# A change to a kernel

A Trainium2 kernel in Tile. Each change is traced through the code before it is run; then its result is given, and at the end why.

## The inputs

The reference program's inputs, by name, type and shape:

~~~text
x: float32 [8, 256, 320]
ctx_2048: float32 [8, 256, 512]
fside_S_0: float32 [256]
L0_xattn_Wq: float32 [320, 320]
L0_xattn_Wk: float32 [320, 512]
L0_xattn_Wv: float32 [320, 512]
L0_xattn_Wk_ip: float32 [320, 512]
L0_xattn_Wv_ip: float32 [320, 512]
L0_xattn_Wo: float32 [320, 320]
L0_xattn_bo: float32 [320]
L1_xattn_W_q: float32 [320, 320]
L1_xattn_W_k: float32 [512, 320]
L1_xattn_W_v: float32 [512, 320]
L1_xattn_W_k_ip: float32 [512, 320]
L1_xattn_W_v_ip: float32 [512, 320]
L1_xattn_W_out: float32 [320, 320]
L1_xattn_b_out: float32 [320]
~~~

## The kernel

This version passes the check below.

~~~python
from contextlib import ExitStack
import concourse.bass as bass
import concourse.tile as tile
from concourse import mybir
from concourse.masks import make_identity
from concourse._compat import with_exitstack
F32 = mybir.dt.float32
AF = mybir.ActivationFunctionType
ALU = mybir.AluOpType
AX = mybir.AxisListType
P = 128
B, S, C = 8, 256, 320
T, E = 256, 512
H, D = 20, 16
NE = E // P
CH = (0, 128, 192)
NC = len(CH)
HEADS = ((0, 8), (0, 8), (4, 8))
NH = S // P
NPAIR = H // 2
UNITS = NH * NPAIR
TXT0 = 77
TXT1 = 252
NIP = T - TXT1
TC1 = TXT1 // 2
SCALE = 0.25
SEM_SCALE = 0.5
EPS2 = 1e-24
WV = D + NIP
WG = TXT1 + 2 * WV
LAG = 3
@with_exitstack
def kernel_body(
    ctx: ExitStack,
    tc: tile.TileContext,
    x: bass.AP,
    xT: bass.AP,
    enc: bass.AP,
    encT: bass.AP,
    mask: bass.AP,
    WqT: bass.AP,
    WkT: bass.AP,
    WvT: bass.AP,
    WkipT: bass.AP,
    WvipT: bass.AP,
    WoT: bass.AP,
    bo: bass.AP,
    Wq1: bass.AP,
    Wk1: bass.AP,
    Wv1: bass.AP,
    Wkip1: bass.AP,
    Wvip1: bass.AP,
    Wo1: bass.AP,
    bo1: bass.AP,
    out: bass.AP,
):
    nc = tc.nc
    const = ctx.enter_context(tc.tile_pool(name="const", bufs=1))
    io = ctx.enter_context(tc.tile_pool(name="io", bufs=2))
    bp = ctx.enter_context(tc.tile_pool(name="bp", bufs=2))
    work = ctx.enter_context(tc.tile_pool(name="work", bufs=3))
    small = ctx.enter_context(tc.tile_pool(name="small", bufs=2))
    PS = bass.MemoryType.PSUM
    ps_sc = ctx.enter_context(tc.tile_pool(name="ps_sc", bufs=2, space=PS))
    ps_mm = ctx.enter_context(tc.tile_pool(name="ps_mm", bufs=2, space=PS))
    ps_y = ctx.enter_context(tc.tile_pool(name="ps_y", bufs=3, space=PS))
    ps_n = ctx.enter_context(tc.tile_pool(name="ps_n", bufs=1, space=PS))
    def mm_tile(name):
        return ps_mm.tile([P, 512], F32, tag="mm", name=name)
    def bc(ap, shape):
        return ap.to_broadcast(shape)
    def load_c(name, w, eng):
        t = const.tile([P, NC, C], F32, tag=name, name=name)
        nc.gpsimd.memset(t[0:64, 2, :], 0.0)
        eng.dma_start(out=t[:, 0:2, :], in_=w[0:256, :].rearrange("(m p) c -> p m c", p=P))
        eng.dma_start(out=t[64:128, 2, :], in_=w[256:320, :])
        return t
    def load_e(name, w, eng, pool=const, tag=None):
        t = pool.tile([P, NE, C], F32, tag=tag or name, name=name)
        eng.dma_start(out=t, in_=w.rearrange("(k p) c -> p k c", p=P))
        return t
    def load_batch(b):
        r = {}
        r["xT"] = io.tile([P, NC, S], F32, tag="xT", name=f"xT_{b}", bufs=1)
        nc.sync.dma_start(
            out=r["xT"][:, 0:2, :], in_=xT[b, 0:256, :].rearrange("(m p) s -> p m s", p=P)
        )
        nc.sync.dma_start(out=r["xT"][:, 2, :], in_=xT[b, CH[2] :, :])
        r["encT"] = io.tile([P, NE, T], F32, tag="encT", name=f"encT_{b}")
        nc.sync.dma_start(out=r["encT"], in_=encT[b].rearrange("(k p) t -> p k t", p=P))
        r["x"] = io.tile([P, NH, C], F32, tag="x", name=f"x_{b}", bufs=1)
        nc.sync.dma_start(out=r["x"], in_=x[b].rearrange("(n p) c -> p n c", p=P))
        return r
    bat = {}
    wq = load_c("wq", WqT, nc.scalar)
    bat[0] = load_batch(0)
    wk = load_e("wk", WkT, nc.scalar)
    wkip = load_e("wkip", WkipT, nc.scalar)
    wv = load_e("wv", WvT, nc.scalar)
    wvip = load_e("wvip", WvipT, nc.scalar)
    wo = load_c("wo", WoT, nc.scalar)
    bo_b = const.tile([P, C], F32, tag="bo_b", name="bo_b")
    nc.scalar.dma_start(out=bo_b, in_=bo.partition_broadcast(P))
    ident = const.tile([P, P], F32, tag="ident", name="ident")
    make_identity(nc, ident)
    def band(t, parts, n, step):
        nc.gpsimd.memset(t, 1.0)
        nc.gpsimd.affine_select(
            out=t, in_=t, compare_op=ALU.is_ge, fill=0.0, base=0,
            pattern=[[-step, n]], channel_multiplier=1,
        )
        nc.gpsimd.affine_select(
            out=t, in_=t, compare_op=ALU.is_ge, fill=0.0, base=step - 1,
            pattern=[[step, n]], channel_multiplier=-1,
        )
    head_m = const.tile([P, 8], F32, tag="head_m", name="head_m")
    band(head_m, P, 8, D)
    tok_m = const.tile([P, 2], F32, tag="tok_m", name="tok_m")
    nc.gpsimd.memset(tok_m, 1.0)
    nc.gpsimd.affine_select(
        out=tok_m[:, 0:1], in_=tok_m[:, 0:1], compare_op=ALU.is_ge, fill=0.0,
        base=TXT0 - 1, pattern=[[0, 1]], channel_multiplier=-1,
    )
    nc.gpsimd.affine_select(
        out=tok_m[:, 1:2], in_=tok_m[:, 1:2], compare_op=ALU.is_ge, fill=0.0,
        base=-TXT0, pattern=[[0, 1]], channel_multiplier=1,
    )
    hn_m = const.tile([H * NIP, H], F32, tag="hn_m", name="hn_m")
    band(hn_m, H * NIP, H, NIP)
    wk1 = load_e("wk1", Wk1, nc.gpsimd)
    wv1 = load_e("wv1", Wv1, nc.gpsimd)
    wkip1 = load_e("wkip1", Wkip1, nc.gpsimd, bp, "gv0")
    wvip1 = load_e("wvip1", Wvip1, nc.gpsimd, bp, "gv1")
    wq1 = load_c("wq1", Wq1, nc.gpsimd)
    wo1 = load_c("wo1", Wo1, nc.gpsimd)
    bo1_b = const.tile([P, C], F32, tag="bo1_b", name="bo1_b")
    nc.gpsimd.dma_start(out=bo1_b, in_=bo1.partition_broadcast(P))
    msk = const.tile([P, NH], F32, tag="msk", name="msk")
    nc.gpsimd.dma_start(
        out=msk, in_=mask.rearrange("(n p) -> p n", p=P), allow_slow_non_contiguous=True
    )
    ip_sb = const.tile([B * NIP, E], F32, tag="ip_sb", name="ip_sb")
    for b in range(B):
        nc.gpsimd.dma_start(out=ip_sb[b * NIP : (b + 1) * NIP, :], in_=enc[b, TXT1:T, :])
    NB = B * NIP
    ipnT = const.tile([P, NE, NB], F32, tag="ipnT", name="ipnT")
    kipA = const.tile([P, NC, NB], F32, tag="kipA", name="kipA")
    vipA = const.tile([NB, C], F32, tag="vipA", name="vipA")
    def image_tokens():
        ipT = work.tile([P, NE, NB], F32, tag="aT", name="ipT", bufs=2)
        ps = mm_tile("ps_ipT")
        for k in range(NE):
            nc.tensor.transpose(
                ps[:, k * NB : (k + 1) * NB], ip_sb[:, k * P : (k + 1) * P], ident[:NB, :NB]
            )
        nc.vector.tensor_copy(ipT.rearrange("p k n -> p (k n)"), ps[:, : NE * NB])
        ps = mm_tile("ps_kip")
        for m, c0 in enumerate(CH):
            for k in range(NE):
                nc.tensor.matmul(
                    ps[:, m * NB : (m + 1) * NB],
                    wkip1[:, k, c0 : c0 + P],
                    ipT[:, k, :],
                    start=(k == 0),
                    stop=(k == NE - 1),
                )
        nc.vector.tensor_copy(kipA.rearrange("p m n -> p (m n)"), ps[:, : NC * NB])
        ps = mm_tile("ps_vip")
        project_rows(ps[:NB, :C], lambda k: ipT[:, k, :], wvip1)
        nc.vector.tensor_copy(vipA, ps[:NB, :C])
        sq = work.tile([NB, E], F32, tag="e", name="ip_sq", bufs=4)
        rn = small.tile([NB, 1], F32, tag="ip_rn", name="ip_rn", bufs=1)
        nc.scalar.activation(sq, ip_sb, AF.Square, accum_out=rn)
        nc.vector.tensor_scalar_max(rn, rn, EPS2)
        nc.scalar.activation(rn, rn, AF.Sqrt)
        nc.vector.reciprocal(rn, rn)
        nc.vector.tensor_scalar_mul(sq, ip_sb, rn)
        ps = mm_tile("ps_ip")
        for k in range(NE):
            nc.tensor.transpose(
                ps[:, k * NB : (k + 1) * NB], sq[:, k * P : (k + 1) * P], ident[:NB, :NB]
            )
        nc.vector.tensor_copy(ipnT.rearrange("p k n -> p (k n)"), ps[:, : NE * NB])
    def project_q(dst, src, w, name):
        for ms in ((0, 1), (2,)):
            ps = mm_tile(f"{name}_{ms[0]}")
            for n, m in enumerate(ms):
                for i in range(NC):
                    nc.tensor.matmul(
                        ps[:, n * S : (n + 1) * S],
                        w[:, i, CH[m] : CH[m] + P],
                        src[:, i, :],
                        start=(i == 0),
                        stop=(i == NC - 1),
                    )
            nc.vector.tensor_scalar_mul(
                dst[:, ms[0] : ms[-1] + 1, :].rearrange("p m s -> p (m s)"),
                ps[:, : len(ms) * S],
                SCALE,
            )
    def project_k(kT, encT_b, parts, name):
        for m, c0 in enumerate(CH):
            ps = mm_tile(f"{name}_{m}")
            for w, t0, t1 in parts:
                for k in range(NE):
                    nc.tensor.matmul(
                        ps[:, t0:t1],
                        w[:, k, c0 : c0 + P],
                        encT_b[:, k, t0:t1],
                        start=(k == 0),
                        stop=(k == NE - 1),
                    )
            nc.vector.tensor_copy(kT[:, m, :], ps[:, : kT.shape[2]])
    def project_rows(ps, lhsT, w):
        for k in range(NE):
            nc.tensor.matmul(ps, lhsT(k), w[:, k, :], start=(k == 0), stop=(k == NE - 1))
    def transposed(src, dst, name):
        ps = mm_tile(f"{name}_ps")
        for m, c0 in enumerate(CH):
            nc.tensor.transpose(ps[:, m * P : (m + 1) * P], src[:, c0 : c0 + P], ident)
        nc.vector.tensor_copy(dst, ps[:, : NC * P].rearrange("p (m s) -> p m s", m=NC))
    def project_out(attn, w, resid, dst, name):
        aT = work.tile([P, NC, P], F32, tag="aT", name=f"{name}_aT", bufs=2)
        transposed(attn, aT, f"{name}_aT")
        ps = mm_tile(f"{name}_o")
        for m in range(NC):
            nc.tensor.matmul(
                ps[:, :C], aT[:, m, :], w[:, m, :], start=(m == 0), stop=(m == NC - 1)
            )
        nc.vector.tensor_tensor(dst, ps[:, :C], resid, ALU.add)
    def scores(qT, kT, half, g, width, name):
        m, j = (g // 4, 2 * (g % 4)) if g < 8 else (2, 2 * (g - 6))
        qz = work.tile([P, 2, P], F32, tag="qz", name=f"{name}_qz")
        nc.gpsimd.tensor_tensor(
            qz,
            bc(qT[:, m, half * P : (half + 1) * P].unsqueeze(1), [P, 2, P]),
            bc(head_m[:, j : j + 2].unsqueeze(2), [P, 2, P]),
            ALU.mult,
        )
        sc = ps_sc.tile([P, 2, width], F32, tag="sc", name=name)
        for i in range(2):
            nc.tensor.matmul(sc[:, i, :], qz[:, i, :], kT[:, m, :], start=True, stop=True)
        return sc
    def transposed_probs(e, tn, name):
        ps = mm_tile(f"{name}_ps")
        v = ps.rearrange("p (a c s) -> p a c s", a=2, c=2)
        for a in range(2):
            for c in range(2):
                nc.tensor.transpose(v[:tn, a, c, :], e[:, a, c * tn : (c + 1) * tn], ident)
        et = work.tile([P, 2, 2, P], F32, tag="et", name=name)
        nc.vector.tensor_copy(et[:tn].rearrange("p a c s -> p (a c s)"), ps[:tn, :])
        return et
    def l0_prep(b):
        r = bat[b]
        r["q"] = bp.tile([P, NC, S], F32, tag="q0", name=f"q0_{b}")
        project_q(r["q"], r["xT"], wq, f"q0_{b}")
        r["k"] = bp.tile([P, NC, T], F32, tag="k0", name=f"k0_{b}")
        project_k(r["k"], r["encT"], [(wk, 0, TXT0), (wkip, TXT0, T)], f"k0_{b}")
        r["va"] = bp.tile([P, H, 2, D], F32, tag="va", name=f"va_{b}")
        for a, w in enumerate((wv, wvip)):
            ps = mm_tile(f"va_{b}_{a}")
            project_rows(ps[:, :C], lambda k: r["encT"][:, k, 0:P], w)
            nc.vector.tensor_scalar_mul(
                r["va"][:, :, a, :],
                ps[:, :C].rearrange("p (h d) -> p h d", d=D),
                tok_m[:, a : a + 1],
            )
        r["vb"] = bp.tile([P, C], F32, tag="vb", name=f"vb_{b}")
        ps = mm_tile(f"vb_{b}")
        project_rows(ps[:, :C], lambda k: r["encT"][:, k, P:T], wvip)
        nc.scalar.copy(r["vb"], ps[:, :C])
        for half in range(NH):
            nc.gpsimd.tensor_tensor(r["x"][:, half, :], r["x"][:, half, :], bo_b, ALU.add)
        r["x1"] = bp.tile([P, NH, C], F32, tag="x1", name=f"x1_{b}")
    def l0_unit(b, half, g):
        r = bat[b]
        if g == 0:
            r["attn"] = work.tile([P, C], F32, tag="attn0", name=f"attn0_{b}_{half}", bufs=2)
        if g % 5 == 0:
            r["den"] = small.tile([P, 10, 2], F32, tag="den0", name=f"den0_{b}_{half}_{g}")
            r["num"] = ps_n.tile([P, 10, 2, D], F32, tag="n0", name=f"n0_{b}_{half}_{g}")
        sc = scores(r["q"], r["k"], half, g, T, f"sc0_{b}_{half}_{g}")
        nmx = small.tile([P, 2, 2], F32, tag="nmx0", name=f"nmx0_{b}_{half}_{g}", bufs=4)
        span = ((0, TXT0), (TXT0, T))
        for a, (t0, t1) in enumerate(span):
            nc.vector.tensor_reduce(nmx[:, :, a], sc[:, :, t0:t1], AX.X, ALU.max, negate=True)
        e = work.tile([P, 2, T], F32, tag="e", name=f"e0_{b}_{half}_{g}", bufs=4)
        j0 = 2 * (g % 5)
        for i in range(2):
            for a, (t0, t1) in enumerate(span):
                nc.scalar.activation(
                    e[:, i, t0:t1],
                    sc[:, i, t0:t1],
                    AF.Exp,
                    bias=nmx[:, i, a : a + 1],
                    accum_out=r["den"][:, j0 + i, a : a + 1],
                )
        et = transposed_probs(e, P, f"et0_{b}_{half}_{g}")
        for i in range(2):
            h = 2 * g + i
            nc.tensor.matmul(
                r["num"][:, j0 + i, :, :].rearrange("p a d -> p (a d)"),
                et[:, i, 0, :],
                r["va"][:, h, :, :].rearrange("p a d -> p (a d)"),
                start=True,
                stop=False,
            )
            nc.tensor.matmul(
                r["num"][:, j0 + i, 1, :],
                et[:, i, 1, :],
                r["vb"][:, h * D : (h + 1) * D],
                start=False,
                stop=True,
            )
        if g % 5 == 4:
            rden = small.tile([P, 10, 2], F32, tag="rden0", name=f"rden0_{b}_{half}_{g}")
            nc.vector.reciprocal(rden, r["den"])
            o = work.tile([P, 10, 2, D], F32, tag="o0", name=f"o0_{b}_{half}_{g}", bufs=2)
            nc.vector.tensor_tensor(
                o, r["num"], bc(rden.unsqueeze(3), [P, 10, 2, D]), ALU.mult
            )
            c0 = (g // 5) * 10 * D
            nc.gpsimd.tensor_tensor(
                r["attn"][:, c0 : c0 + 10 * D].rearrange("p (h d) -> p h d", d=D),
                o[:, :, 0, :],
                o[:, :, 1, :],
                ALU.add,
            )
        if g == NPAIR - 1:
            project_out(r["attn"], wo, r["x"][:, half, :], r["x1"][:, half, :], f"p0_{b}_{half}")
    def l1_kv(b):
        r = bat[b]
        encT_b = r["encT"]
        r["k1"] = bp.tile([P, NC, TXT1], F32, tag="k1", name=f"k1_{b}")
        project_k(r["k1"], encT_b, [(wk1, 0, TXT1)], f"k1_{b}")
        r["gv"] = [
            bp.tile([TC1, NPAIR, WG], F32, tag=f"gv{c}", name=f"gv{c}_{b}") for c in range(2)
        ]
        for c, gv in enumerate(r["gv"]):
            cols = slice(c * TC1, (c + 1) * TC1)
            ps = mm_tile(f"g{c}_{b}")
            for k in range(NE):
                nc.tensor.matmul(
                    ps[:TC1, :TXT1],
                    encT_b[:, k, cols],
                    encT_b[:, k, 0:TXT1],
                    start=(k == 0),
                    stop=(k == NE - 1),
                )
            for a in range(2):
                nc.scalar.mul(
                    gv[:, 0, WV + a * TC1 : WV + (a + 1) * TC1],
                    ps[:TC1, a * TC1 : (a + 1) * TC1],
                    1.0 if a == c else 2.0,
                )
            g0 = gv[:, 0, WV : WV + TXT1]
            nc.gpsimd.tensor_copy(
                gv[:, 1:, WV : WV + TXT1], bc(g0.unsqueeze(1), [TC1, NPAIR - 1, TXT1])
            )
            ps = mm_tile(f"v1_{b}_{c}")
            project_rows(ps[:TC1, :C], lambda k: encT_b[:, k, cols], wv1)
            for k in range(NE):
                nc.tensor.matmul(
                    ps[:TC1, C : C + NIP],
                    encT_b[:, k, cols],
                    ipnT[:, k, b * NIP : (b + 1) * NIP],
                    start=(k == 0),
                    stop=(k == NE - 1),
                )
            v = ps[:TC1, :C].rearrange("p (g a d) -> p g a d", a=2, d=D)
            for a, c0 in enumerate((0, WV + TXT1)):
                nc.scalar.copy(gv[:, :, c0 : c0 + D], v[:, :, a, :])
                nc.vector.tensor_copy(
                    gv[:, :, c0 + D : c0 + WV],
                    bc(ps[:TC1, C : C + NIP].unsqueeze(1), [TC1, NPAIR, NIP]),
                )
        ips = slice(b * NIP, (b + 1) * NIP)
        r["kip"] = bp.tile([P, NC, 8, NIP], F32, tag="kip", name=f"kip_{b}")
        for m in range(NC):
            nc.vector.tensor_tensor(
                r["kip"][:, m, :, :],
                bc(kipA[:, m, ips].unsqueeze(1), [P, 8, NIP]),
                bc(head_m.unsqueeze(2), [P, 8, NIP]),
                ALU.mult,
            )
        pick = bp.tile([NB, H, NIP], F32, tag="pick", name=f"pick_{b}", bufs=1)
        nc.gpsimd.tensor_copy(pick, bc(ident[:NB, ips].unsqueeze(1), [NB, H, NIP]))
        ps = mm_tile(f"vip_{b}")
        nc.tensor.matmul(
            ps[: H * NIP, :C], pick.rearrange("p h n -> p (h n)"), vipA, start=True, stop=True
        )
        r["vip"] = bp.tile([H * NIP, H, D], F32, tag="vip", name=f"vip_{b}")
        nc.vector.tensor_tensor(
            r["vip"],
            ps[: H * NIP, :C].rearrange("p (h d) -> p h d", d=D),
            bc(hn_m.unsqueeze(2), [H * NIP, H, D]),
            ALU.mult,
        )
    def l1_q(b):
        r = bat[b]
        x1T = bp.tile([P, NC, S], F32, tag="x1T", name=f"x1T_{b}", bufs=1)
        for half in range(NH):
            cols = slice(half * P, (half + 1) * P)
            transposed(r["x1"][:, half, :], x1T[:, :, cols], f"x1T_{b}_{half}")
        r["q1"] = bp.tile([P, NC, S], F32, tag="q1", name=f"q1_{b}")
        project_q(r["q1"], x1T, wq1, f"q1_{b}")
        for half in range(NH):
            nc.gpsimd.tensor_tensor(r["x1"][:, half, :], r["x1"][:, half, :], bo1_b, ALU.add)
        r["den1"] = small.tile([P, NH, H], F32, tag="den1", name=f"den1_{b}")
        r["n2"] = small.tile([P, NH, H], F32, tag="n2", name=f"n2_{b}")
        r["num1"] = bp.tile([P, NH, H, WV], F32, tag="num1", name=f"num1_{b}")
        r["aip"] = bp.tile([P, NH, H * NIP], F32, tag="aip", name=f"aip_{b}")
        ps = mm_tile(f"aip_{b}")
        for half in range(NH):
            for m, (j0, j1) in enumerate(HEADS):
                n = (j1 - j0) * NIP
                c0 = half * H * NIP + m * 8 * NIP
                nc.tensor.matmul(
                    ps[:, c0 : c0 + n],
                    r["q1"][:, m, half * P : (half + 1) * P],
                    r["kip"][:, m, j0:j1, :].rearrange("p h n -> p (h n)"),
                    start=True,
                    stop=True,
                )
        nc.vector.tensor_copy(r["aip"].rearrange("p n w -> p (n w)"), ps[:, : NH * H * NIP])
    def l1_unit(b, half, g):
        r = bat[b]
        sc = scores(r["q1"], r["k1"], half, g, TXT1, f"sc1_{b}_{half}_{g}")
        nmx = small.tile([P, 2], F32, tag="nmx1", name=f"nmx1_{b}_{half}_{g}", bufs=4)
        nc.vector.tensor_reduce(nmx, sc, AX.X, ALU.max, negate=True)
        e = work.tile([P, 2, TXT1], F32, tag="e", name=f"e1_{b}_{half}_{g}", bufs=4)
        for i in range(2):
            h = 2 * g + i
            nc.scalar.activation(
                e[:, i, :],
                sc[:, i, :],
                AF.Exp,
                bias=nmx[:, i : i + 1],
                accum_out=r["den1"][:, half, h : h + 1],
            )
        et = transposed_probs(e, TC1, f"et1_{b}_{half}_{g}")
        for i in range(2):
            h = 2 * g + i
            y = ps_y.tile([P, TXT1 + WV], F32, tag="y", name=f"y_{b}_{half}_{h}")
            full = slice(0, WV + TXT1) if i == 0 else slice(WV, WG)
            part = slice(0, WV + TC1) if i == 0 else slice(WV + TC1, WG)
            into = slice(0, WV + TC1) if i == 0 else slice(TC1, TXT1 + WV)
            g0 = WV if i == 0 else 0
            v0 = 0 if i == 0 else TXT1
            nc.tensor.matmul(
                y, et[:TC1, i, 1 - i, :], r["gv"][1 - i][:, g, full], start=True, stop=False
            )
            nc.tensor.matmul(
                y[:, into], et[:TC1, i, i, :], r["gv"][i][:, g, part], start=False, stop=True
            )
            ye = work.tile([P, TXT1], F32, tag="ye", name=f"ye_{b}_{half}_{h}", bufs=1)
            nc.vector.tensor_tensor_reduce(
                ye, y[:, g0 : g0 + TXT1], e[:, i, :], op0=ALU.mult, op1=ALU.add,
                scale=1.0, scalar=0.0, accum_out=r["n2"][:, half, h : h + 1],
            )
            nc.scalar.copy(r["num1"][:, half, h, :], y[:, v0 : v0 + WV])
    def l1_tail(b):
        r = bat[b]
        N2 = NH * H
        den = r["den1"].rearrange("p n h -> p (n h)")
        n2 = r["n2"].rearrange("p n h -> p (n h)")
        def flat(name):
            return small.tile([P, N2], F32, tag=name, name=f"{name}_{b}", bufs=1)
        def wide(name):
            return small.tile([P, NH, H, NIP], F32, tag=name, name=f"{name}_{b}", bufs=1)
        def by_n(t):
            return bc(t.rearrange("p (n h) -> p n h", n=NH).unsqueeze(3), [P, NH, H, NIP])
        num, aip = r["num1"], r["aip"]
        rden = flat("rden1")
        nc.vector.reciprocal(rden, den)
        nrm = flat("nrm")
        nc.vector.tensor_tensor(nrm, den, den, ALU.mult)
        nc.vector.scalar_tensor_tensor(nrm, nrm, EPS2, n2, ALU.mult, ALU.max)
        nc.scalar.activation(nrm, nrm, AF.Sqrt)
        nc.vector.reciprocal(nrm, nrm)
        fus = wide("fus")
        nc.vector.tensor_tensor(fus, num[:, :, :, D:], by_n(nrm), ALU.mult)
        f2 = fus.rearrange("p n h k -> p n (h k)")
        nc.vector.scalar_tensor_tensor(f2, f2, SEM_SCALE, aip, ALU.mult, ALU.add)
        mx = flat("mx")
        nc.vector.tensor_reduce(
            mx, fus.rearrange("p n h k -> p (n h) k"), AX.X, ALU.max
        )
        nc.vector.tensor_tensor(fus, fus, by_n(mx), ALU.subtract)
        nc.scalar.activation(fus, fus, AF.Exp)
        g = flat("gip")
        nc.vector.tensor_reduce(g, fus.rearrange("p n h k -> p (n h) k"), AX.X, ALU.add)
        nc.vector.reciprocal(g, g)
        for half in range(NH):
            nc.vector.tensor_scalar_mul(
                g[:, half * H : (half + 1) * H],
                g[:, half * H : (half + 1) * H],
                msk[:, half : half + 1],
            )
        nc.vector.tensor_tensor(fus, fus, by_n(g), ALU.mult)
        ps = mm_tile(f"pT_{b}")
        for half in range(NH):
            nc.tensor.transpose(
                ps[: H * NIP, half * P : (half + 1) * P],
                fus[:, half, :, :].rearrange("p h k -> p (h k)"),
                ident,
            )
        pT = small.tile([H * NIP, NH * P], F32, tag="pT", name=f"pT_sb_{b}")
        nc.vector.tensor_copy(pT, ps[: H * NIP, : NH * P])
        for half in range(NH):
            ps = mm_tile(f"ipo_{b}_{half}")
            nc.tensor.matmul(
                ps[:, :C],
                pT[:, half * P : (half + 1) * P],
                r["vip"].rearrange("p h d -> p (h d)"),
                start=True,
                stop=True,
            )
            attn = work.tile([P, C], F32, tag="attn1", name=f"attn1_{b}_{half}", bufs=2)
            nc.vector.tensor_tensor(
                attn.rearrange("p (h d) -> p h d", d=D),
                num[:, half, :, 0:D],
                bc(rden[:, half * H : (half + 1) * H].unsqueeze(2), [P, H, D]),
                ALU.mult,
            )
            nc.vector.tensor_tensor(attn, attn, ps[:, :C], ALU.add)
            osb = work.tile([P, C], F32, tag="osb", name=f"osb_{b}_{half}", bufs=2)
            project_out(attn, wo1, r["x1"][:, half, :], osb, f"p1_{b}_{half}")
            nc.sync.dma_start(out=out[b, half * P : (half + 1) * P, :], in_=osb)
        del bat[b]
    l0_prep(0)
    n_units = B * UNITS
    shift = UNITS + LAG
    for n in range(n_units + shift + 3):
        b, u = divmod(n, UNITS)
        if n < n_units:
            l0_unit(b, u // NPAIR, u % NPAIR)
            if u == 2 and b + 1 < B:
                bat[b + 1] = load_batch(b + 1)
            if u == 8:
                if b == 0:
                    image_tokens()
                l1_kv(b)
            if u == 14 and b + 1 < B:
                l0_prep(b + 1)
        if n >= UNITS and u == 0 and b <= B:
            l1_q(b - 1)
        if shift <= n < n_units + shift:
            b1, u1 = divmod(n - shift, UNITS)
            l1_unit(b1, u1 // NPAIR, u1 % NPAIR)
        b1, u1 = divmod(n - shift - 2, UNITS)
        if n >= shift + 2 and u1 == UNITS - 1:
            l1_tail(b1)
_OUTS = [((B, S, C), "float32")]
def kernel(**inputs):
    import numpy as _np
    import concourse.bacc as _bacc
    import concourse.tile as _tile
    from concourse import mybir as _mybir
    from concourse.bass_utils import run_bass_kernel_spmd as _run
    def get(name):
        return _np.asarray(inputs[name])
    x, enc = get("x"), get("ctx_2048")
    given = {
        "x": x,
        "xT": x.transpose(0, 2, 1),
        "enc": enc,
        "encT": enc.transpose(0, 2, 1),
        "mask": get("fside_S_0"),
        "WqT": get("L0_xattn_Wq").T,
        "WkT": get("L0_xattn_Wk").T,
        "WvT": get("L0_xattn_Wv").T,
        "WkipT": get("L0_xattn_Wk_ip").T,
        "WvipT": get("L0_xattn_Wv_ip").T,
        "WoT": get("L0_xattn_Wo").T,
        "bo": get("L0_xattn_bo"),
        "Wq1": get("L1_xattn_W_q"),
        "Wk1": get("L1_xattn_W_k"),
        "Wv1": get("L1_xattn_W_v"),
        "Wkip1": get("L1_xattn_W_k_ip"),
        "Wvip1": get("L1_xattn_W_v_ip"),
        "Wo1": get("L1_xattn_W_out"),
        "bo1": get("L1_xattn_b_out"),
    }
    nc = _bacc.Bacc("TRN2", target_bir_lowering=False, num_devices=1)
    arrays, args = {}, []
    for name, a in given.items():
        a = _np.ascontiguousarray(a)
        arrays[f"in_{name}_dram"] = a
        args.append(
            nc.dram_tensor(
                f"in_{name}_dram", a.shape, _mybir.dt.from_np(a.dtype), kind="ExternalInput"
            ).ap()
        )
    for i, (shape, dtype) in enumerate(_OUTS):
        dt = _mybir.dt.from_np(_np.dtype(dtype))
        args.append(nc.dram_tensor(f"out_{i}_dram", shape, dt, kind="ExternalOutput").ap())
    with _tile.TileContext(nc) as tc:
        kernel_body(tc, *args)
    r = _run(nc, [arrays], core_ids=[0])
    got = tuple(r.results[0][f"out_{i}_dram"] for i in range(len(_OUTS)))
    return got[0]
~~~

## The check

Each version is built for the chip and then run in the instruction-level simulator with its race detector on. The run must end, and the outputs must be finite and agree with the reference within bounds. A version can fail by a data race, a semaphore race, a deadlock, NaN or inf, wrong values, a read of memory that it has not written, or a refusal by the build. The simulator fills memory that was never written with NaN and refuses most reads of bytes that still belong to an earlier tile. Tile gives a tile its slot at its first write; tiles of one tag take their slots in the order in which the code first writes them, while other ready work may be reordered; a deadlock over slots is found when the kernel is built.

## Change 1, to the kernel above

~~~diff
--- before.py
+++ after.py
@@ -15,10 +15,12 @@
 NE = E // P
 CH = (0, 128, 192)
 NC = len(CH)
+PAIRS = [(m, 8 * m + j, 8 * m + j + 4) for m in range(2) for j in range(4)]
+PAIRS += [(2, 16 + j, 18 + j) for j in range(2)]
 HEADS = ((0, 8), (0, 8), (4, 8))
 NH = S // P
 NPAIR = H // 2
-UNITS = NH * NPAIR
+HP = P // 2
 TXT0 = 77
 TXT1 = 252
 NIP = T - TXT1
@@ -28,7 +30,7 @@
 EPS2 = 1e-24
 WV = D + NIP
 WG = TXT1 + 2 * WV
-LAG = 3
+LAG = 2
 @with_exitstack
 def kernel_body(
     ctx: ExitStack,
@@ -63,21 +65,30 @@
     PS = bass.MemoryType.PSUM
     ps_sc = ctx.enter_context(tc.tile_pool(name="ps_sc", bufs=2, space=PS))
     ps_mm = ctx.enter_context(tc.tile_pool(name="ps_mm", bufs=2, space=PS))
-    ps_y = ctx.enter_context(tc.tile_pool(name="ps_y", bufs=3, space=PS))
-    ps_n = ctx.enter_context(tc.tile_pool(name="ps_n", bufs=1, space=PS))
+    ps_y = ctx.enter_context(tc.tile_pool(name="ps_y", bufs=2, space=PS))
     def mm_tile(name):
         return ps_mm.tile([P, 512], F32, tag="mm", name=name)
     def bc(ap, shape):
         return ap.to_broadcast(shape)
-    def load_c(name, w, eng):
-        t = const.tile([P, NC, C], F32, tag=name, name=name)
+    def load_c(name, w, eng, again=0):
+        t = const.tile([P, NC, C + again], F32, tag=name, name=name)
         nc.gpsimd.memset(t[0:64, 2, :], 0.0)
-        eng.dma_start(out=t[:, 0:2, :], in_=w[0:256, :].rearrange("(m p) c -> p m c", p=P))
-        eng.dma_start(out=t[64:128, 2, :], in_=w[256:320, :])
+        for c0, c1, d0 in ((0, C, 0), (C - again, C, C)):
+            if c0 < c1:
+                to = slice(d0, d0 + c1 - c0)
+                eng.dma_start(
+                    out=t[:, 0:2, to], in_=w[0:256, c0:c1].rearrange("(m p) c -> p m c", p=P)
+                )
+                eng.dma_start(out=t[64:128, 2, to], in_=w[256:320, c0:c1])
         return t
-    def load_e(name, w, eng, pool=const, tag=None):
-        t = pool.tile([P, NE, C], F32, tag=tag or name, name=name)
-        eng.dma_start(out=t, in_=w.rearrange("(k p) c -> p k c", p=P))
+    def load_e(name, w, eng, pool=const, tag=None, again=0):
+        t = pool.tile([P, NE, C + again], F32, tag=tag or name, name=name)
+        for c0, c1, d0 in ((0, C, 0), (C - again, C, C)):
+            if c0 < c1:
+                eng.dma_start(
+                    out=t[:, :, d0 : d0 + c1 - c0],
+                    in_=w[:, c0:c1].rearrange("(k p) c -> p k c", p=P),
+                )
         return t
     def load_batch(b):
         r = {}
@@ -92,10 +103,10 @@
         nc.sync.dma_start(out=r["x"], in_=x[b].rearrange("(n p) c -> p n c", p=P))
         return r
     bat = {}
-    wq = load_c("wq", WqT, nc.scalar)
+    wq = load_c("wq", WqT, nc.scalar, again=HP)
     bat[0] = load_batch(0)
-    wk = load_e("wk", WkT, nc.scalar)
-    wkip = load_e("wkip", WkipT, nc.scalar)
+    wk = load_e("wk", WkT, nc.scalar, again=HP)
+    wkip = load_e("wkip", WkipT, nc.scalar, again=HP)
     wv = load_e("wv", WvT, nc.scalar)
     wvip = load_e("wvip", WvipT, nc.scalar)
     wo = load_c("wo", WoT, nc.scalar)
@@ -115,6 +126,9 @@
         )
     head_m = const.tile([P, 8], F32, tag="head_m", name="head_m")
     band(head_m, P, 8, D)
+    pair_m = const.tile([P, 6], F32, tag="pair_m", name="pair_m")
+    nc.vector.tensor_tensor(pair_m[:, 0:4], head_m[:, 0:4], head_m[:, 4:8], ALU.add)
+    nc.vector.tensor_tensor(pair_m[:, 4:6], head_m[:, 0:2], head_m[:, 6:8], ALU.add)
     tok_m = const.tile([P, 2], F32, tag="tok_m", name="tok_m")
     nc.gpsimd.memset(tok_m, 1.0)
     nc.gpsimd.affine_select(
@@ -127,11 +141,11 @@
     )
     hn_m = const.tile([H * NIP, H], F32, tag="hn_m", name="hn_m")
     band(hn_m, H * NIP, H, NIP)
-    wk1 = load_e("wk1", Wk1, nc.gpsimd)
+    wk1 = load_e("wk1", Wk1, nc.gpsimd, again=HP)
     wv1 = load_e("wv1", Wv1, nc.gpsimd)
-    wkip1 = load_e("wkip1", Wkip1, nc.gpsimd, bp, "gv0")
+    wkip1 = load_e("wkip1", Wkip1, nc.gpsimd, bp, "gv0", HP)
     wvip1 = load_e("wvip1", Wvip1, nc.gpsimd, bp, "gv1")
-    wq1 = load_c("wq1", Wq1, nc.gpsimd)
+    wq1 = load_c("wq1", Wq1, nc.gpsimd, again=HP)
     wo1 = load_c("wo1", Wo1, nc.gpsimd)
     bo1_b = const.tile([P, C], F32, tag="bo1_b", name="bo1_b")
     nc.gpsimd.dma_start(out=bo1_b, in_=bo1.partition_broadcast(P))
@@ -142,6 +156,8 @@
     ip_sb = const.tile([B * NIP, E], F32, tag="ip_sb", name="ip_sb")
     for b in range(B):
         nc.gpsimd.dma_start(out=ip_sb[b * NIP : (b + 1) * NIP, :], in_=enc[b, TXT1:T, :])
+    def columns(w, k, m):
+        return w[:, k, m * P : (m + 1) * P]
     NB = B * NIP
     ipnT = const.tile([P, NE, NB], F32, tag="ipnT", name="ipnT")
     kipA = const.tile([P, NC, NB], F32, tag="kipA", name="kipA")
@@ -155,11 +171,11 @@
             )
         nc.vector.tensor_copy(ipT.rearrange("p k n -> p (k n)"), ps[:, : NE * NB])
         ps = mm_tile("ps_kip")
-        for m, c0 in enumerate(CH):
+        for m in range(NC):
             for k in range(NE):
                 nc.tensor.matmul(
                     ps[:, m * NB : (m + 1) * NB],
-                    wkip1[:, k, c0 : c0 + P],
+                    columns(wkip1, k, m),
                     ipT[:, k, :],
                     start=(k == 0),
                     stop=(k == NE - 1),
@@ -168,7 +184,7 @@
         ps = mm_tile("ps_vip")
         project_rows(ps[:NB, :C], lambda k: ipT[:, k, :], wvip1)
         nc.vector.tensor_copy(vipA, ps[:NB, :C])
-        sq = work.tile([NB, E], F32, tag="e", name="ip_sq", bufs=4)
+        sq = work.tile([NB, E], F32, tag="e", name="ip_sq")
         rn = small.tile([NB, 1], F32, tag="ip_rn", name="ip_rn", bufs=1)
         nc.scalar.activation(sq, ip_sb, AF.Square, accum_out=rn)
         nc.vector.tensor_scalar_max(rn, rn, EPS2)
@@ -188,7 +204,7 @@
                 for i in range(NC):
                     nc.tensor.matmul(
                         ps[:, n * S : (n + 1) * S],
-                        w[:, i, CH[m] : CH[m] + P],
+                        columns(w, i, m),
                         src[:, i, :],
                         start=(i == 0),
                         stop=(i == NC - 1),
@@ -199,13 +215,13 @@
                 SCALE,
             )
     def project_k(kT, encT_b, parts, name):
-        for m, c0 in enumerate(CH):
+        for m in range(NC):
             ps = mm_tile(f"{name}_{m}")
             for w, t0, t1 in parts:
                 for k in range(NE):
                     nc.tensor.matmul(
                         ps[:, t0:t1],
-                        w[:, k, c0 : c0 + P],
+                        columns(w, k, m),
                         encT_b[:, k, t0:t1],
                         start=(k == 0),
                         stop=(k == NE - 1),
@@ -228,27 +244,33 @@
                 ps[:, :C], aT[:, m, :], w[:, m, :], start=(m == 0), stop=(m == NC - 1)
             )
         nc.vector.tensor_tensor(dst, ps[:, :C], resid, ALU.add)
-    def scores(qT, kT, half, g, width, name):
-        m, j = (g // 4, 2 * (g % 4)) if g < 8 else (2, 2 * (g - 6))
-        qz = work.tile([P, 2, P], F32, tag="qz", name=f"{name}_qz")
-        nc.gpsimd.tensor_tensor(
-            qz,
-            bc(qT[:, m, half * P : (half + 1) * P].unsqueeze(1), [P, 2, P]),
-            bc(head_m[:, j : j + 2].unsqueeze(2), [P, 2, P]),
-            ALU.mult,
-        )
-        sc = ps_sc.tile([P, 2, width], F32, tag="sc", name=name)
-        for i in range(2):
-            nc.tensor.matmul(sc[:, i, :], qz[:, i, :], kT[:, m, :], start=True, stop=True)
+    def scores(qT, kT, g, width, name):
+        m = PAIRS[g][0]
+        qz = work.tile([P, S], F32, tag="qz", name=f"{name}_qz")
+        j = g % 4 if m < 2 else g - 4
+        nc.gpsimd.tensor_scalar_mul(qz, qT[:, m, :], pair_m[:, j : j + 1])
+        sc = ps_sc.tile([P, 2, NH, T], F32, tag="sc", name=name)
+        for half in range(NH):
+            for i in range(2):
+                rows = slice(i * HP, (i + 1) * HP)
+                nc.tensor.matmul(
+                    sc[:, i, half, :width],
+                    qz[rows, half * P : (half + 1) * P],
+                    kT[rows, m, :],
+                    start=True,
+                    stop=True,
+                )
         return sc
-    def transposed_probs(e, tn, name):
+    def transposed_probs(e, i, tn, name):
         ps = mm_tile(f"{name}_ps")
-        v = ps.rearrange("p (a c s) -> p a c s", a=2, c=2)
-        for a in range(2):
-            for c in range(2):
-                nc.tensor.transpose(v[:tn, a, c, :], e[:, a, c * tn : (c + 1) * tn], ident)
-        et = work.tile([P, 2, 2, P], F32, tag="et", name=name)
-        nc.vector.tensor_copy(et[:tn].rearrange("p a c s -> p (a c s)"), ps[:tn, :])
+        v = ps.rearrange("p (c n s) -> p c n s", c=2, n=NH)
+        for c in range(2):
+            for half in range(NH):
+                nc.tensor.transpose(
+                    v[:tn, c, half, :], e[:, i, half, c * tn : (c + 1) * tn], ident
+                )
+        et = work.tile([P, 2, NH, P], F32, tag="et", name=name, bufs=5)
+        nc.vector.tensor_copy(et[:tn].rearrange("p c n s -> p (c n s)"), ps[:tn, :])
         return et
     def l0_prep(b):
         r = bat[b]
@@ -272,62 +294,81 @@
         for half in range(NH):
             nc.gpsimd.tensor_tensor(r["x"][:, half, :], r["x"][:, half, :], bo_b, ALU.add)
         r["x1"] = bp.tile([P, NH, C], F32, tag="x1", name=f"x1_{b}")
-    def l0_unit(b, half, g):
-        r = bat[b]
+    def l0_scores(b, g):
+        r = bat[b]
+        r["sc0"] = scores(r["q"], r["k"], g, T, f"sc0_{b}_{g}")
+    def l0_unit(b, g):
+        r = bat[b]
+        m = PAIRS[g][0]
+        g0, gn = 4 * m, (4 if m < 2 else 2)
         if g == 0:
-            r["attn"] = work.tile([P, C], F32, tag="attn0", name=f"attn0_{b}_{half}", bufs=2)
-        if g % 5 == 0:
-            r["den"] = small.tile([P, 10, 2], F32, tag="den0", name=f"den0_{b}_{half}_{g}")
-            r["num"] = ps_n.tile([P, 10, 2, D], F32, tag="n0", name=f"n0_{b}_{half}_{g}")
-        sc = scores(r["q"], r["k"], half, g, T, f"sc0_{b}_{half}_{g}")
-        nmx = small.tile([P, 2, 2], F32, tag="nmx0", name=f"nmx0_{b}_{half}_{g}", bufs=4)
+            r["attn"] = [
+                work.tile([P, C], F32, tag="attn0", name=f"attn0_{b}_{half}", bufs=3)
+                for half in range(NH)
+            ]
+        if g == g0:
+            r["den"] = small.tile([P, NH, 4, 2, 2], F32, tag="den0", name=f"den0_{b}_{g}")
+            r["num"] = work.tile([P, NH, 4, 2, 2, D], F32, tag="num0", name=f"num0_{b}_{g}", bufs=2)
+        sc = r["sc0"]
+        nmx = small.tile([P, 2, NH, 2], F32, tag="nmx0", name=f"nmx0_{b}_{g}", bufs=3)
         span = ((0, TXT0), (TXT0, T))
         for a, (t0, t1) in enumerate(span):
-            nc.vector.tensor_reduce(nmx[:, :, a], sc[:, :, t0:t1], AX.X, ALU.max, negate=True)
-        e = work.tile([P, 2, T], F32, tag="e", name=f"e0_{b}_{half}_{g}", bufs=4)
-        j0 = 2 * (g % 5)
+            nc.vector.tensor_reduce(nmx[:, :, :, a], sc[:, :, :, t0:t1], AX.X, ALU.max, negate=True)
+        e = work.tile([P, 2, NH, T], F32, tag="e", name=f"e0_{b}_{g}")
         for i in range(2):
-            for a, (t0, t1) in enumerate(span):
-                nc.scalar.activation(
-                    e[:, i, t0:t1],
-                    sc[:, i, t0:t1],
-                    AF.Exp,
-                    bias=nmx[:, i, a : a + 1],
-                    accum_out=r["den"][:, j0 + i, a : a + 1],
-                )
-        et = transposed_probs(e, P, f"et0_{b}_{half}_{g}")
+            for half in range(NH):
+                for a, (t0, t1) in enumerate(span):
+                    nc.scalar.activation(
+                        e[:, i, half, t0:t1],
+                        sc[:, i, half, t0:t1],
+                        AF.Exp,
+                        bias=nmx[:, i, half, a : a + 1],
+                        accum_out=r["den"][:, half, g - g0, i, a : a + 1],
+                    )
+        ets = [transposed_probs(e, i, P, f"et0_{b}_{g}_{i}") for i in range(2)]
+        n = ps_y.tile([P, NH, 2, 2, D], F32, tag="y", name=f"n0_{b}_{g}")
         for i in range(2):
-            h = 2 * g + i
-            nc.tensor.matmul(
-                r["num"][:, j0 + i, :, :].rearrange("p a d -> p (a d)"),
-                et[:, i, 0, :],
-                r["va"][:, h, :, :].rearrange("p a d -> p (a d)"),
-                start=True,
-                stop=False,
-            )
-            nc.tensor.matmul(
-                r["num"][:, j0 + i, 1, :],
-                et[:, i, 1, :],
-                r["vb"][:, h * D : (h + 1) * D],
-                start=False,
-                stop=True,
-            )
-        if g % 5 == 4:
-            rden = small.tile([P, 10, 2], F32, tag="rden0", name=f"rden0_{b}_{half}_{g}")
-            nc.vector.reciprocal(rden, r["den"])
-            o = work.tile([P, 10, 2, D], F32, tag="o0", name=f"o0_{b}_{half}_{g}", bufs=2)
-            nc.vector.tensor_tensor(
-                o, r["num"], bc(rden.unsqueeze(3), [P, 10, 2, D]), ALU.mult
-            )
-            c0 = (g // 5) * 10 * D
-            nc.gpsimd.tensor_tensor(
-                r["attn"][:, c0 : c0 + 10 * D].rearrange("p (h d) -> p h d", d=D),
-                o[:, :, 0, :],
-                o[:, :, 1, :],
-                ALU.add,
-            )
+            h = PAIRS[g][1 + i]
+            for half in range(NH):
+                nc.tensor.matmul(
+                    n[:, half, i, :, :].rearrange("p a d -> p (a d)"),
+                    ets[i][:, 0, half, :],
+                    r["va"][:, h, :, :].rearrange("p a d -> p (a d)"),
+                    start=True,
+                    stop=False,
+                )
+                nc.tensor.matmul(
+                    n[:, half, i, 1, :],
+                    ets[i][:, 1, half, :],
+                    r["vb"][:, h * D : (h + 1) * D],
+                    start=False,
+                    stop=True,
+                )
+        nc.scalar.copy(
+            r["num"][:, :, g - g0, :, :, :].rearrange("p n i a d -> p n (i a d)"),
+            n.rearrange("p n i a d -> p n (i a d)"),
+        )
+        if g == g0 + gn - 1:
+            num, den = r["num"], r["den"]
+            rden = small.tile([P, NH, 4, 2, 2], F32, tag="rden0", name=f"rden0_{b}_{g}")
+            for half in range(NH):
+                dv = den[:, half, :gn].rearrange("p g i a -> p (g i a)")
+                rv = rden[:, half, :gn].rearrange("p g i a -> p (g i a)")
+                nv = num[:, half, :gn].rearrange("p g i a d -> p (g i a) d")
+                nc.vector.reciprocal(rv, dv)
+                nc.vector.tensor_tensor(nv, nv, bc(rv.unsqueeze(2), [P, gn * 4, D]), ALU.mult)
+                c0 = m * P
+                at = r["attn"][half][:, c0 : c0 + gn * 2 * D].rearrange(
+                    "p (i j d) -> p j i d", i=2, d=D
+                )
+                nc.gpsimd.tensor_tensor(
+                    at, num[:, half, :gn, :, 0, :], num[:, half, :gn, :, 1, :], ALU.add
+                )
         if g == NPAIR - 1:
-            project_out(r["attn"], wo, r["x"][:, half, :], r["x1"][:, half, :], f"p0_{b}_{half}")
+            for half in range(NH):
+                project_out(
+                    r["attn"][half], wo, r["x"][:, half, :], r["x1"][:, half, :], f"p0_{b}_{half}"
+                )
     def l1_kv(b):
         r = bat[b]
         encT_b = r["encT"]
@@ -367,9 +408,13 @@
                     start=(k == 0),
                     stop=(k == NE - 1),
                 )
-            v = ps[:TC1, :C].rearrange("p (g a d) -> p g a d", a=2, d=D)
+            v = ps[:TC1, 0:256].rearrange("p (m i j d) -> p i m j d", m=2, i=2, d=D)
+            w = ps[:TC1, 256:C].rearrange("p (i j d) -> p i j d", i=2, d=D)
             for a, c0 in enumerate((0, WV + TXT1)):
-                nc.scalar.copy(gv[:, :, c0 : c0 + D], v[:, :, a, :])
+                nc.scalar.copy(
+                    gv[:, 0:8, c0 : c0 + D].rearrange("p (m j) d -> p m j d", m=2), v[:, a]
+                )
+                nc.scalar.copy(gv[:, 8:10, c0 : c0 + D], w[:, a])
                 nc.vector.tensor_copy(
                     gv[:, :, c0 + D : c0 + WV],
                     bc(ps[:TC1, C : C + NIP].unsqueeze(1), [TC1, NPAIR, NIP]),
@@ -423,42 +468,47 @@
                     stop=True,
                 )
         nc.vector.tensor_copy(r["aip"].rearrange("p n w -> p (n w)"), ps[:, : NH * H * NIP])
-    def l1_unit(b, half, g):
-        r = bat[b]
-        sc = scores(r["q1"], r["k1"], half, g, TXT1, f"sc1_{b}_{half}_{g}")
-        nmx = small.tile([P, 2], F32, tag="nmx1", name=f"nmx1_{b}_{half}_{g}", bufs=4)
-        nc.vector.tensor_reduce(nmx, sc, AX.X, ALU.max, negate=True)
-        e = work.tile([P, 2, TXT1], F32, tag="e", name=f"e1_{b}_{half}_{g}", bufs=4)
+    def l1_scores(b, g):
+        r = bat[b]
+        r["sc1"] = scores(r["q1"], r["k1"], g, TXT1, f"sc1_{b}_{g}")
+    def l1_unit(b, g):
+        r = bat[b]
+        sc = r["sc1"]
+        nmx = small.tile([P, 2, NH], F32, tag="nmx1", name=f"nmx1_{b}_{g}", bufs=3)
+        nc.vector.tensor_reduce(nmx, sc[:, :, :, :TXT1], AX.X, ALU.max, negate=True)
+        e = work.tile([P, 2, NH, T], F32, tag="e", name=f"e1_{b}_{g}")
         for i in range(2):
-            h = 2 * g + i
-            nc.scalar.activation(
-                e[:, i, :],
-                sc[:, i, :],
-                AF.Exp,
-                bias=nmx[:, i : i + 1],
-                accum_out=r["den1"][:, half, h : h + 1],
-            )
-        et = transposed_probs(e, TC1, f"et1_{b}_{half}_{g}")
+            h = PAIRS[g][1 + i]
+            for half in range(NH):
+                nc.scalar.activation(
+                    e[:, i, half, :TXT1],
+                    sc[:, i, half, :TXT1],
+                    AF.Exp,
+                    bias=nmx[:, i, half : half + 1],
+                    accum_out=r["den1"][:, half, h : h + 1],
+                )
         for i in range(2):
-            h = 2 * g + i
-            y = ps_y.tile([P, TXT1 + WV], F32, tag="y", name=f"y_{b}_{half}_{h}")
+            h = PAIRS[g][1 + i]
+            et = transposed_probs(e, i, TC1, f"et1_{b}_{g}_{i}")
             full = slice(0, WV + TXT1) if i == 0 else slice(WV, WG)
             part = slice(0, WV + TC1) if i == 0 else slice(WV + TC1, WG)
             into = slice(0, WV + TC1) if i == 0 else slice(TC1, TXT1 + WV)
             g0 = WV if i == 0 else 0
             v0 = 0 if i == 0 else TXT1
-            nc.tensor.matmul(
-                y, et[:TC1, i, 1 - i, :], r["gv"][1 - i][:, g, full], start=True, stop=False
-            )
-            nc.tensor.matmul(
-                y[:, into], et[:TC1, i, i, :], r["gv"][i][:, g, part], start=False, stop=True
-            )
-            ye = work.tile([P, TXT1], F32, tag="ye", name=f"ye_{b}_{half}_{h}", bufs=1)
-            nc.vector.tensor_tensor_reduce(
-                ye, y[:, g0 : g0 + TXT1], e[:, i, :], op0=ALU.mult, op1=ALU.add,
-                scale=1.0, scalar=0.0, accum_out=r["n2"][:, half, h : h + 1],
-            )
-            nc.scalar.copy(r["num1"][:, half, h, :], y[:, v0 : v0 + WV])
+            for half in range(NH):
+                y = ps_y.tile([P, TXT1 + WV], F32, tag="y", name=f"y_{b}_{half}_{h}")
+                nc.tensor.matmul(
+                    y, et[:TC1, 1 - i, half, :], r["gv"][1 - i][:, g, full], start=True, stop=False
+                )
+                nc.tensor.matmul(
+                    y[:, into], et[:TC1, i, half, :], r["gv"][i][:, g, part], start=False, stop=True
+                )
+                ye = work.tile([P, TXT1], F32, tag="ye", name=f"ye_{b}_{half}_{h}", bufs=1)
+                nc.vector.tensor_tensor_reduce(
+                    ye, y[:, g0 : g0 + TXT1], e[:, i, half, :TXT1], op0=ALU.mult, op1=ALU.add,
+                    scale=1.0, scalar=0.0, accum_out=r["n2"][:, half, h : h + 1],
+                )
+                nc.scalar.copy(r["num1"][:, half, h, :], y[:, v0 : v0 + WV])
     def l1_tail(b):
         r = bat[b]
         N2 = NH * H
@@ -529,27 +579,31 @@
             nc.sync.dma_start(out=out[b, half * P : (half + 1) * P, :], in_=osb)
         del bat[b]
     l0_prep(0)
-    n_units = B * UNITS
-    shift = UNITS + LAG
-    for n in range(n_units + shift + 3):
-        b, u = divmod(n, UNITS)
+    n_units = B * NPAIR
+    shift = NPAIR + LAG
+    for n in range(n_units + shift + 2):
+        b, g = divmod(n, NPAIR)
+        b1, g1 = divmod(n - shift, NPAIR)
+        if n >= NPAIR and g == 0 and b <= B:
+            l1_q(b - 1)
         if n < n_units:
-            l0_unit(b, u // NPAIR, u % NPAIR)
-            if u == 2 and b + 1 < B:
+            l0_scores(b, g)
+        if shift <= n < n_units + shift:
+            l1_scores(b1, g1)
+        if n < n_units:
+            l0_unit(b, g)
+            if g == 1 and b + 1 < B:
                 bat[b + 1] = load_batch(b + 1)
-            if u == 8:
+            if g == 4:
                 if b == 0:
                     image_tokens()
                 l1_kv(b)
-            if u == 14 and b + 1 < B:
+            if g == 7 and b + 1 < B:
                 l0_prep(b + 1)
-        if n >= UNITS and u == 0 and b <= B:
-            l1_q(b - 1)
         if shift <= n < n_units + shift:
-            b1, u1 = divmod(n - shift, UNITS)
-            l1_unit(b1, u1 // NPAIR, u1 % NPAIR)
-        b1, u1 = divmod(n - shift - 2, UNITS)
-        if n >= shift + 2 and u1 == UNITS - 1:
+            l1_unit(b1, g1)
+        b1, g1 = divmod(n - shift - 1, NPAIR)
+        if n >= shift + 1 and g1 == NPAIR - 1:
             l1_tail(b1)
 _OUTS = [((B, S, C), "float32")]
 def kernel(**inputs):
~~~

### Trace

1. Hunks in the diff's order.
 - Constants: `PAIRS`, `HP = 64`, `LAG = 2`; `UNITS` goes.
 - PSUM pools: `ps_y` 3 to 2 slots, `ps_n` removed.
 - `load_c`, `load_e`: `again` widens a weight tile to C + 64 columns (wq, wk, wkip, wk1, wkip1, wq1).
 - `pair_m` is new; `columns` replaces the `CH` column slice in the projections.
 - `ip_sq`: tag "e" at the pool default of 3.
 - `scores`: one `qz` [P, 256], K=64 matmuls, `sc` [P, 2, NH, T].
 - `transposed_probs`: per head and both halves, `et` bufs=5.
 - `l0_unit`: both halves, `attn0` bufs=3, `num0` in SBUF, `n` in tag "y", `o0` gone.
 - `l1_kv`: `gv` in pair order. `l1_unit`: both halves, `e` [P, 2, NH, T].
 - Driver: 10 steps per batch, scores issued ahead.

2. PSUM space. `sc` holds 2·2·256·4 = 4096 B, two banks, times 2 slots = 4 banks. "mm" takes 2. "y" takes 2: `n` is 512 B and `y` is (252+20)·4 = 1088 B. The total is 8 of 8 banks, so PSUM fits.

3. Do the K=64 row tiles collide? `sc[:, i, half, :width]` starts at float i·512 + half·256, so i=0 stays in the tile's first bank and i=1 in its second. Rows `i * HP` give row tile 0 for i=0 and 64 for i=1. The Trainium skill's PSUM page warns of different row tiles writing one bank; here each row tile has its own bank. Each matmul is a complete group, so the second `start=True` in a bank clears only bits that no later accumulation needs. Closed by the index `i` standing before `half`.

4. Head mapping. For g=0, m=0: heads 0 and 4; `pair_m[:, 0]` keeps rows 0–15 and 64–79. For g=5, m=1: heads 9 and 13, column 1, rows 16–31 and 80–95. For g=9, m=2, column 5: `head_m[:, 1] + head_m[:, 7]`, rows 16–31 and 112–127. `columns(w, k, 2)` is columns 256–383, which is channels 256–319 twice. Rows 16–31 are head 17 and rows 112–127 are head 19, equal to `PAIRS[9]`. `aip` with HEADS (4, 8) still meets heads 16–19 in rows 64–127. The input side keeps `CH` and the zeroed rows `t[0:64, 2, :]`, whose memset covers the 64 extra columns too.

5. Are the extra columns written? For again=64 the second tuple is (256, 320, 320), destination 320–383. For again=0 it is (320, 320, 320), and `if c0 < c1` skips it. Every column has a writer. `wkip1` is 6144 B in a gv0 slot of 11680 B.

6. `l0_unit` accumulation. In `n`, each (half, i) starts 32 columns with `start=True` and then adds to the last 16 with `start=False`. The next group starts only after that, so no open group loses its bits. `num` and `den` are read only through `:gn`, so the unused slots 2 and 3 at m=2 stay unread. The output view "p (i j d) -> p j i d" gives channel 128m + 64i + 16j for m<2 and 256 + 32i + 16j for m=2, the heads of PAIRS.

7. `gv` order. `v` is (i, m, j, d) over 256 channels, and `v[:, a]` fills g = 4m+j with head 8m+4a+j. `w[:, a]` fills g=8,9 with heads 16+2a+j. This matches the use in `l1_unit`.

8. Slots over time. Batch b's last `l1_unit` is at n = 10b+21 and its tail at 10b+22. `l1_kv(b+2)` is at 10b+24, so gv, k1, kip and vip have two live generations at most. The loop ends at n=93; tail(7) runs at n=92. `l1_q(7)` runs at n=80, before `l1_scores(7, 0)` at n=82. `x1_{b+2}` is first written at 10b+29. `attn0` needs two of three slots. The single x slot makes batch b+1's load wait for `project_out` of b; a store frees `osb`, which nothing needs before the next tail. No cycle appears.

9. SBUF space, since `e`, `et`, `num0`, `attn0` and the weights all grow. In bytes per partition, padded to 32. Const: wq, wq1 4608 each = 9216; wk, wkip, wk1 6144 each = 18432; wv, wvip, wv1 5120 each = 15360; wo, wo1 7680; bo_b, bo1_b, vipA 3840; ident 512; head_m, pair_m, tok_m, msk 128; hn_m 96; ip_sb 2048; ipnT 512; kipA 384. Sum 58208.

10. io: xT 3072, encT 2·4096, x 2560 = 13824. bp: gv0 and gv1 4·11680 = 46720; q0, k0, q1 6144 each = 18432; va 5120; vb 2560; x1 5120; k1 2·3040 = 6080; kip 768; pick 320; vip 2560; x1T 3072; num1 6400; aip 1280. Sum 98432.

11. work: aT 3072; e 3·4096 = 12288; qz 3072; et 5·2048 = 10240; attn0 3840; num0 4096; ye 1024; attn1 2560; osb 2560. Sum 42752. small: den0 and rden0 512; nmx0 and nmx1 192; den1 and n2 640; ip_rn 32; four flats 640; fus 640; pT 2048. Sum 4704.

12. Total 58208 + 13824 + 98432 + 42752 + 4704 = 217920 B, or 212.8 KiB. The Trainium skill's SBUF page gives 224 KiB active less 16 KiB of DMA-descriptor scratch, about 208 KiB = 212992 B. The excess is 4928 B.

13. Does the same sum admit the passing version? Growth is weights 4608, pair_m 32, e 4096, et 4096, attn0 1280, num0 for o0 4096 − 2560 = 1536, small tiles 128: 15776 B. The former total is 202144 B, 197.4 KiB, under the limit. The method agrees with that pass. Could padding explain the excess? Padding adds well under 1 KiB over all these tiles, so the total stays above 212992 B. All pools are entered on one ExitStack and live together, so no pool reuses another's range.

14. Weighing. Mapping, banks, accumulation and slot lifetimes close. The only fault found is space: 217920 B asked of about 212992 B, met at build time before anything runs. The margin of 4.8 KiB rests on the 16 KiB scratch being reserved, which the kernel's gpsimd DMAs make likely. The forecast is a refusal for lack of SBUF space.

Verdict before the run: the build refuses it (chance of passing: 20 in 100).

### Result

The version was refused by the build.

~~~text
ValueError: Not enough space for pool "work" with 41.75 kb per partition, max_allocated=0 in MemoryType.SB. There was 41.375 kb per partition left
  Pool allocated at kernel.py:63
  line 653, in kernel: kernel_body(tc, *args)
~~~

## Trying a fix

Step 12 found it. The message gives "work" 41.75 kb, step 11's 42752 B, against 41.375 kb left; "small" still needs step 11's 4704 B. A repair must free 5088 B: two `et` slots give 4096, the third `attn0` slot 1280.

~~~diff
--- before.py
+++ after.py
@@ -270,5 +270,5 @@
                     v[:tn, c, half, :], e[:, i, half, c * tn : (c + 1) * tn], ident
                 )
-        et = work.tile([P, 2, NH, P], F32, tag="et", name=name, bufs=5)
+        et = work.tile([P, 2, NH, P], F32, tag="et", name=name, bufs=3)
         nc.vector.tensor_copy(et[:tn].rearrange("p c n s -> p (c n s)"), ps[:tn, :])
         return et
@@ -304,5 +304,5 @@
         if g == 0:
             r["attn"] = [
-                work.tile([P, C], F32, tag="attn0", name=f"attn0_{b}_{half}", bufs=3)
+                work.tile([P, C], F32, tag="attn0", name=f"attn0_{b}_{half}", bufs=2)
                 for half in range(NH)
             ]
~~~

The pool "work" falls to 37376 B and with "small" needs 42080 B of 42368 B, so 288 B remain. `l0_unit` holds two `et` tiles at once and `l1_unit` one, so three slots cannot close a cycle; both `attn0` tiles are released by `project_out` before the next batch writes them. The risks are the thin margin and a fault in the rewritten attention that the refusal hid. Chance of passing: 80 in 100.

The patched version passed the check.

The check passes, so the two slot cuts bring both `work` and `small` within the space; each hunk was not tested alone, and the patched version was not run on a chip. The patch cures the fault by asking for less. It gives up the deeper buffering of `et` and `attn0`, back at the three and two slots they had before the change, and so room for overlap. `ye` is another place, if its product can overwrite `e`, which nothing reads afterwards.

## Why change 1 failed

Pools on one ExitStack live together, so each must fit in the SBUF that the pools opened before it leave; the message applies this rule to `work`, and the Trainium skill's SBUF page gives the size that bounds them all. Before the change these lines were protected by smaller demand: three 2048 B `et` slots, four 2048 B `e` slots, two `attn0` slots and weight tiles of C columns kept the total about 10 KiB below the limit.

On a chip. The build refuses this version, so no program exists and nothing reaches a chip.

The trace in hindsight. The forecast was right. Steps 9 to 12 decided it; the 42752 B for `work` in step 11 equals the message's figure to the byte. The result settles step 14's doubt whether the DMA scratch is reserved. The three earlier sums plus 42368 B give 212832 B, 160 B below the limit used in step 12; the message does not explain those bytes. Hence the whole excess is 5088 B rather than 4928 B, and the build stopped 384 B short at `work`, before `small`. The patched version frees 5376 B.

Step 13 is false in "small tiles 128: 15776 B". `den0` and `rden0` together grow by 128 B, but `nmx0` and `nmx1` shrink by 32 B each, so the net is 64 B. Growth is 15712 B and the former total 202208 B, not "202144 B".

To carry over. When a change widens weight tiles and enlarges work tiles in a kernel near the SBUF limit, add every tag as slots times largest padded tile, pool by pool in opening order, including the small pool that opens after the one that grew.
